# A change to a kernel

A Trainium2 kernel in Tile. Each change is traced through the code before it is run; then its result is given, and at the end why.

## The inputs

From the reference program:

~~~python
kernel_name = 'mk_perceiver_d1_seqx_r2_5fee95'
~~~

The reference program's inputs, by name, type and shape:

~~~text
x: float32 [32, 64, 512]
ctx_1024: float32 [32, 1601, 512]
mask_BxS2_bk0: bool [32, 1601]
L0_xattn_rms_scale: float32 [512]
L0_xattn_q_w: float32 [4, 512, 128]
L0_xattn_kv_w: float32 [2, 1, 512, 128]
L0_xattn_out_w: float32 [4, 128, 512]
L0_attn_WQ: float32 [512, 512]
L0_attn_WK: float32 [512, 512]
L0_attn_WV: float32 [512, 512]
L0_attn_WO: float32 [512, 512]
L0_ffn_W_fc: float32 [2048, 512]
L0_ffn_ln_w: float32 [2048]
L0_ffn_ln_b: float32 [2048]
L0_ffn_W_proj: float32 [512, 2048]
~~~

## The kernel

This version passes the check below. Parts that the changes do not touch are left out, as marked.

~~~python
from contextlib import ExitStack
import numpy as np
import concourse.bass as bass
import concourse.tile as tile
from concourse import mybir
from concourse._compat import with_exitstack
from concourse.masks import make_identity
F32 = mybir.dt.float32
I32 = mybir.dt.int32
F32R = mybir.dt.float32r
U8 = mybir.dt.uint8
AF = mybir.ActivationFunctionType
ALU = mybir.AluOpType
AX = mybir.AxisListType
PSUM = bass.MemoryType.PSUM
P = 128
B, T, D = 32, 64, 512
S = 1601
NT = B * T // P
DC = D // P
NH, HD = 4, 128
MASK_FILL = -2.3819763e38
HEADS, DK = 16, 32
CAUSAL_FILL = -3.0e38
FF = 2048
GA = 2
GT = 4
FC = FF // P
NC = -(-S // P)
NQ = NH * T
SPANS = [(0, 3 * P), (3 * P, 3 * P), (6 * P, 3 * P), (9 * P, S - 9 * P)]
HALVES = [7] * 4 + [6] * 7 + [5] * 6 + [4] * 5 + [3] * 5 + [2] * 4 + [1]
def paired():
    order = []
    for odd in (1, 0):
        of = [r for r in range(B) if HALVES[r] % 2 == odd]
        half = len(of) // 2
        order += [(of[k], of[-1 - k]) for k in range(half)]
    kinds = [(HALVES[r], HALVES[q]) for r, q in order]
    turn = [(7, 1), (7, 3), (5, 3), (5, 5), (6, 4), (4, 4), (6, 2)]
    return [r for kind in turn for pair, k in zip(order, kinds) if k == kind for r in pair]
ORDER = paired()
CAP = [HALVES[r] for r in ORDER]
PAIRS = list(zip(CAP[::2], CAP[1::2]))
# ... lines 45 to 47 left out
TABLE = [WHOLE.index(PART.get(k, k)) for k in PAIRS]
SKIP = [(sum(PART.get(k, k)) - sum(k)) // 2 for k in PAIRS]
# ... lines 50 to 52 left out
def perceiver_kernel(ctx: ExitStack, tc: tile.TileContext, a: dict, out: bass.AP):
# ... lines 54 to 57 left out
    const = ctx.enter_context(tc.tile_pool(name="const", bufs=1))
    xpool = ctx.enter_context(tc.tile_pool(name="xres", bufs=1))
    small = ctx.enter_context(tc.tile_pool(name="small", bufs=4))
    norm = ctx.enter_context(tc.tile_pool(name="norm", bufs=2))
# ... lines 62 to 65 left out
    neghalf = const.tile([P, HEADS], F32, name="neghalf")
    nc.vector.memset(neghalf, -0.5)
    xs = [xpool.tile([P, D], F32, tag=f"x{t}", name=f"x{t}") for t in range(NT)]
    bank = const.tile([P, 4, FF], F32, name="bank")
    attention_weights = {
        k: bank[:, i].rearrange("p (c d) -> p c d", d=D) for i, k in enumerate(("WQ", "WK", "WV", "WO"))
    }
    qT_all = bank.rearrange("p c (s h t) -> p (c s) h t", h=NH, t=T)
    def centred(src, gain, eps, name):
        stats = small.tile([P, 6], F32, tag="stats", name=f"stats_{name}")
        nc.vector.bn_stats(stats, src)
        mv = small.tile([P, 2], F32, tag="mv", name=f"mv_{name}")
        nc.vector.bn_aggr(mv, stats)
        rs = small.tile([P, 1], F32, tag="rs", name=f"rs_{name}")
        nc.vector.tensor_scalar(rs, mv[:, 1:2], gain, eps, ALU.mult, ALU.add)
        nc.gpsimd.tensor_tensor(rs, rs, neghalf[:, 0:1], ALU.pow)
# ... lines 82 to 87 stand in the diff
    turned_probs = wo.rearrange("p h (k q) -> p (h k) q", q=P)
    ints = const.tile([1, B + 1], I32, name="ints")
    with ExitStack() as st:
        q1 = st.enter_context(tc.tile_pool(name="q1", bufs=1))
        q2 = st.enter_context(tc.tile_pool(name="q2", bufs=2))
        q4 = st.enter_context(tc.tile_pool(name="q4", bufs=4))
        qs_t = st.enter_context(tc.tile_pool(name="qs_t", bufs=2, space=PSUM))
        qs_q = st.enter_context(tc.tile_pool(name="qs_q", bufs=4, space=PSUM))
        qs_r = st.enter_context(tc.tile_pool(name="qs_r", bufs=1, space=PSUM))
        wq = q1.tile([P, DC, NH, HD], F32, name="wq")
        scale1 = q1.tile([P, DC], F32, name="scale1")
        qcos = q1.tile([P, T], F32, name="qcos")
        qsin = q1.tile([P, T], F32, name="qsin")
        m8 = q1.tile([P, B, NC], U8, name="m8")
# ... lines 102 to 104 left out
        def fetch(t):
            raws[t] = q4.tile([P, D], F32, tag="xraw", name=f"xraw_{t}")
# ... lines 107 to 126 left out
        nc.vector.tensor_scalar(scale1, scale1, 1.0, None, ALU.add)
        def query_input(g):
            xT = q2.tile([P, DC, 2 * P], F32, tag="xT", name=f"xT_{g}")
            for i in range(2):
                t = 2 * g + i
                xn = centred(raws.pop(t), 1.0 + 1e-6, 1e-11, f"q{t}")
                tp = qs_t.tile([P, DC, P], F32, tag="tp", name=f"tpq_{t}")
                for c in range(DC):
                    nc.tensor.transpose(tp[:, c, :], xn[:, c * P : (c + 1) * P], ident)
                nc.scalar.copy(xT[:, :, i * P : (i + 1) * P], tp)
                if t + 4 < NT:
                    fetch(t + 4)
            return xT
        def queries(g, xT):
            for h in range(NH):
                ps = qs_q.tile([P, 4, T], F32, tag="q", name=f"q_{g}_{h}")
                for c in range(DC):
                    nc.tensor.matmul(
                        ps.rearrange("p b t -> p (b t)"),
                        wq[:, c, h, :],
                        xT[:, c, :],
# ... lines 148 to 150 left out
                t = q2.tile([P, 4, T], F32, tag="rt", name=f"rtq_{g}_{h}")
                u = q2.tile([P, 4, T], F32, tag="ru", name=f"ruq_{g}_{h}")
                wide = lambda v: v.unsqueeze(1).to_broadcast([v.shape[0], 4, T])
                nc.vector.tensor_tensor(t[:H], ps[H:], wide(qsin[H:]), ALU.mult)
                nc.vector.tensor_tensor(t[H:], ps[:H], wide(qsin[:H]), ALU.mult)
                nc.vector.tensor_tensor(u, ps, wide(qcos), ALU.mult)
                nc.gpsimd.tensor_tensor(qT_all[:, 4 * g : 4 * g + 4, h, :], u, t, ALU.add)
        def ranks():
            mf = q1.tile([P, B, NC], F32, name="mf")
            nc.vector.tensor_copy(mf, m8)
            halves = q1.tile([B, B, 2, NC], F32, name="halves")
            for k in range(2):
# ... lines 163 to 171 left out
                nc.vector.scalar_tensor_tensor(
                    halves[:, :, k],
# ... lines 174 to 177 left out
                    ALU.mult,
                )
            need = q1.tile([B, B], F32, name="need")
            nc.vector.tensor_reduce(need, halves.rearrange("p b k c -> p b (k c)"), AX.X, ALU.max)
            key = q1.tile([B, B], F32, name="key")
            nc.vector.scalar_tensor_tensor(key, need, float(B), table[:, 0], ALU.mult, ALU.add)
            own = q1.tile([B, B], F32, name="own")
            nc.vector.tensor_tensor(own, key, table[:, 1], ALU.mult)
            mine = q1.tile([B, 1], F32, name="mine")
            nc.vector.tensor_reduce(mine, own, AX.X, ALU.add)
            above = q1.tile([B, B], F32, name="above")
            nc.vector.tensor_scalar(above, key, mine, None, ALU.is_gt)
            rank = q1.tile([B, 1], F32, name="rank")
            nc.vector.tensor_reduce(rank, above, AX.X, ALU.add)
# ... lines 192 to 203 left out
        xT = query_input(0)
        for c in range(DC):
            (nc.gpsimd if c % 2 else nc.vector).tensor_scalar(
                wq[:, c], wq[:, c], scale1[:, c : c + 1], None, ALU.mult
            )
        for g in range(B // 4):
            after = query_input(g + 1) if g + 1 < B // 4 else None
            queries(g, xT)
            if g == 0:
                ranks()
                for c in range(DC):
                    nc.gpsimd.tensor_scalar(
                        wkv[:, c], wkv[:, c], scale1[:, c : c + 1], None, ALU.mult
                    )
            xT = after
# ... lines 219 to 221 left out
    def sequence(i, engine=mybir.EngineType.SP):
        return nc.values_load(
            ints[:, i : i + 1],
            engines=[engine],
            min_val=0,
            max_val=B - 1,
            skip_runtime_bounds_check_because="a permutation of the sequences, made by ranking them",
        )
    def cross_last():
# ... lines 231 to 233 left out
        p1 = st.enter_context(tc.tile_pool(name="p1", bufs=1))
# ... lines 235 to 239 left out
        ps_pt = st.enter_context(tc.tile_pool(name="ps_pt", bufs=2, space=PSUM))
        ps_m = st.enter_context(tc.tile_pool(name="ps_m", bufs=2, space=PSUM))
# ... lines 242 to 247 left out
        def parts(p):
            n, m = PAIRS[p]
            return (0, n * T), (n * T, m * T)
        def load(p):
# ... lines 252 to 254 left out
            for j in range(tiles(p)):
                nats[p, j] = natp.tile([P, D], F32, tag="nat", name=f"nat_{p}_{j}")
            for s, (v, (at, n)) in enumerate(zip(vals, parts(p))):
                src = a["ctxT"][bass.ds(v, 1)].rearrange("b (c p) s -> p (b c) s", p=P)
                nc.sync.dma_start(ct[:, :, at : at + n], src[:, :, S - n :])
                done = 0
                while done < n:
                    j, row = divmod(at + done, P)
                    w = min(P - row, n - done)
                    src = mem[bass.ds(v, 1), S - n + done : S - n + done + w, :]
                    nc.sync.dma_start(
                        nats[p, j][row : row + w, :], src.rearrange("b s d -> (b s) d")
                    )
                    done += w
                nc.sync.dma_start(
                    m8[:, at : at + n], a["mask"][bass.ds(v, 1), S - n :].to_broadcast([P, n])
                )
                nc.sync.dma_start(
                    xs[p][s * T : (s + 1) * T, :], a["x"][bass.ds(v, 1)].rearrange("b t d -> (b t) d")
# ... lines 274 to 289 left out
        def square(p, j):
            if j == 0:
                mss[p] = small.tile([P, WIN], F32, tag="ms", name=f"ms_{p}")
            sq = p1.tile([P, D], F32, tag="sq", name=f"sq_{p}_{j}")
            nc.scalar.activation(
                sq, nats.pop((p, j)), AF.Square, accum_out=mss[p][:, j : j + 1]
            )
        def inverse_rms(p):
            n = tiles(p)
            r = small.tile([P, WIN], F32, tag="rstd", name=f"rstd_{p}")
            nc.vector.tensor_scalar(r[:, :n], mss.pop(p)[:, :n], 1.0 / D, 1e-6, ALU.mult, ALU.add)
            nc.gpsimd.tensor_tensor(r[:, :n], r[:, :n], neghalf[:, :n], ALU.pow)
            rstds[p] = r
            bias = p2.tile([P, N], F32, tag="bias", name=f"bias_{p}")
            nc.gpsimd.tensor_scalar(
                bias[:, : n * P], m8s.pop(p)[:, : n * P], -1.0, -MASK_FILL, ALU.add, ALU.mult
            )
            biases[p] = bias
        def project(p, j):
            if j == 0:
                kvs[p] = late3.tile([P, WIN, 2, HD], F32, tag="kv", name=f"kv_{p}")
            ps = ps_kv.tile([P, 2, HD], F32, tag="kv", name=f"kvp_{p}_{j}")
# ... lines 312 to 319 left out
            nc.scalar.activation(kvs[p][:, j], ps, AF.Copy, scale=rstds[p][:, j : j + 1])
        def rotate(p):
            n, at = tiles(p), SKIP[p]
            kn = kvs[p][:, :n, 0]
            co, si = (tabs[p][:, k, at : at + n] for k in range(2))
            t = p1.tile([P, WIN, HD], F32, tag="rt", name=f"rt_{p}")
            kr = p2.tile([P, WIN, HD], F32, tag="kr", name=f"kr_{p}")
            nc.gpsimd.tensor_tensor(kr[:, :n], kn, co, ALU.mult)
            nc.vector.tensor_tensor(t[:, :n, :H], kn[:, :, H:], si[:, :, H:], ALU.mult)
            nc.vector.tensor_tensor(t[:, :n, H:], kn[:, :, :H], si[:, :, :H], ALU.mult)
            nc.gpsimd.tensor_tensor(kr[:, :n], kr[:, :n], t[:, :n], ALU.add)
            krs[p] = kr
        def turn_keys(p):
            n, kr = tiles(p), krs.pop(p)
            kT = p2.tile([P, N], F32, tag="kT", name=f"kT_{p}")
            for j0 in range(0, n, 4):
                m = min(4, n - j0)
                tp = ps_m.tile([P, 4 * P], F32, tag="mm", name=f"kt_{p}_{j0}")
                for j in range(m):
                    nc.tensor.transpose(tp[:, j * P : (j + 1) * P], kr[:, j0 + j, :], ident)
                nc.vector.tensor_copy(kT[:, j0 * P : (j0 + m) * P], tp[:, : m * P])
            kTs[p] = kT
        def logits(p, s):
            if s == 0:
                probs[p] = late3.tile([P, 2, N], F32, tag="pr", name=f"pr_{p}")
                tops[p] = small.tile([P, 2, 2], F32, tag="top", name=f"top_{p}")
            at, n = parts(p)[s]
            cols = slice(at, at + n)
            for k in range(2):
                ps = ps_lg.tile([P, 512], F32, tag="lg", name=f"lgp_{p}_{s}_{k}")
# ... lines 350 to 356 left out
                nc.vector.tensor_tensor_reduce(
# ... lines 358 to 362 left out
                    ALU.add,
# ... lines 364 to 366 left out
            nc.vector.tensor_scalar(tops[p][:, s], tops[p][:, s], -1.0, None, ALU.mult)
        def exponentials(p, s):
            if s == 0:
                tots[p] = small.tile([P, 2, 2], F32, tag="tot", name=f"tot_{p}")
            at, n = parts(p)[s]
# ... lines 372 to 386 left out
        def turn_probs(p):
            n, pr = tiles(p), probs.pop(p)
            pT = late2.tile([P, WIN, NQ], F32, tag="pT", name=f"pT_{p}")
            for j in range(0, n, 2):
                m = min(2, n - j)
                tp = ps_pt.tile([P, 2, NQ], F32, tag="pt", name=f"pt_{p}_{j}")
                for l in range(m):
                    at = slice((j + l) * P, (j + l + 1) * P)
# ... lines 395 to 399 left out
        def attend(p, pT):
            kv = kvs.pop(p)
            encT = late2.tile([P, NH, 2, T], F32, tag="encT", name=f"encT_{p}")
            encs = [ps_m.tile([P, NQ], F32, tag="mm", name=f"enc_{p}_{s}") for s in range(2)]
            for s, (at, n) in enumerate(parts(p)):
                done = 0
# ... lines 406 to 421 left out
            o = ps_m.tile([P, D], F32, tag="mm", name=f"xo_{p}")
# ... lines 423 to 436 left out
        for p in range(NT + 2):
            now, last, old = p < NT, 0 < p <= NT, p > 1
            n = tiles(p) if now else 0
            ahead = tiles(p + 1) if p + 1 < NT else 0
# ... lines 441 to 485 left out
        cross_out(NT - 1)
        st.close()
    def cross_all():
# ... lines 489 to 495 left out
        p1 = st.enter_context(tc.tile_pool(name="p1", bufs=1))
        ps_kv = st.enter_context(tc.tile_pool(name="ps_kv", bufs=3, space=PSUM))
        ps_lg = st.enter_context(tc.tile_pool(name="ps_lg", bufs=2, space=PSUM))
        ps_m = st.enter_context(tc.tile_pool(name="ps_m", bufs=2, space=PSUM))
# ... lines 500 to 503 left out
        def load_wide(b, k):
            s0, w = SPANS[k]
            ct = ctp.tile([P, DC, SPANS[-1][1]], F32, tag="ct", name=f"ct_{b}_{k}")
            src = a["ctxT"][b].rearrange("(c p) s -> p c s", p=P)
            nc.sync.dma_start(ct[:, :, :w], src[:, :, s0 : s0 + w])
            cts[b, k] = ct
        def load_long(b, c0):
            ids = range(c0, min(NC, c0 + 2))
            nat = natp.tile([P, 2, D], F32, tag="nat", name=f"nat_{b}_{c0}")
            if rows(ids[-1]) == P:
                src = mem[b, c0 * P : (ids[-1] + 1) * P, :]
                nc.sync.dma_start(nat, src.rearrange("(c p) d -> p c d", p=P))
# ... lines 516 to 518 left out
        def squares(b, c0):
            if c0 == 0:
                msqs[b] = small.tile([P, NC], F32, tag="msq", name=f"msq_{b}")
                rstds[b] = small.tile([P, NC], F32, tag="rstd", name=f"rstd_{b}")
            nat = nats.pop((b, c0))
            for j, c in enumerate(range(c0, min(NC, c0 + 2))):
                n = rows(c)
                sq = p1.tile([P, D], F32, tag="sq", name=f"sq_{b}_{c}")
                nc.scalar.activation(
                    sq[:n], nat[:n, j, :], AF.Square, accum_out=msqs[b][:n, c : c + 1]
                )
        def inverse_rms(b, c0, c1):
            n = rows(c1 - 1) if c1 - c0 == 1 else P
            m, r = msqs[b][:n, c0:c1], rstds[b][:n, c0:c1]
            nc.vector.tensor_scalar(r, m, 1.0 / D, 1e-6, ALU.mult, ALU.add)
            nc.gpsimd.tensor_tensor(r, r, neghalf[:n, : c1 - c0], ALU.pow)
# ... lines 535 to 542 left out
        for t in range(NT):
            nc.scalar.dma_start(xs[t], x_in[t * P : (t + 1) * P, :])
# ... lines 545 to 547 left out
        nc.gpsimd.tensor_scalar(bias, m8, -1.0, -MASK_FILL, ALU.add, ALU.mult)
        def keys(b, k):
# ... lines 550 to 552 left out
            ps = ps_kv.tile([P, 512], F32, tag="kv", name=f"pk_{b}_{k}")
# ... lines 554 to 557 left out
            t = p2.tile([P, SPANS[-1][1]], F32, tag="rt", name=f"rt_{b}_{k}")
            u = p2.tile([P, SPANS[-1][1]], F32, tag="ru", name=f"ru_{b}_{k}")
            at = slice(s0, s0 + w)
            nc.vector.tensor_tensor(t[:H, :w], ps[H:, :w], ksin[H:, at], ALU.mult)
            nc.vector.tensor_tensor(t[H:, :w], ps[:H, :w], ksin[:H, at], ALU.mult)
            nc.vector.tensor_tensor(u[:, :w], ps[:, :w], kcos[:, at], ALU.mult)
            nc.gpsimd.tensor_tensor(kTs[b][:, at], u[:, :w], t[:, :w], ALU.add)
        def values(b, k):
# ... lines 566 to 568 left out
            ct = cts.pop((b, k))
            ps = ps_kv.tile([P, 512], F32, tag="kv", name=f"pv_{b}_{k}")
# ... lines 571 to 574 left out
            vT = p2.tile([P, SPANS[-1][1]], F32, tag="vT", name=f"vT_{b}_{k}")
            nc.scalar.copy(vT[:, :w], ps[:, :w])
            vTs[b, k] = vT
        def values_turned(b, k):
            vT, v, r = vTs.pop((b, k)), vs[b], rstds[b]
            tp = ps_m.tile([P, 4, HD], F32, tag="mm", name=f"vt_{b}_{k}")
            c0 = SPANS[k][0] // P
            ids = range(c0, c0 + 3 if k < 3 else NC)
            for j, c in enumerate(ids):
                n = rows(c)
                nc.tensor.transpose(tp[:n, j, :], vT[:, j * P : j * P + n], ident)
            nc.vector.tensor_tensor(
                v[:, c0 : c0 + 3, :],
                tp[:, :3, :],
                r[:, c0 : c0 + 3].unsqueeze(2).to_broadcast([P, 3, HD]),
                ALU.mult,
            )
            if k == 3:
                n = rows(NC - 1)
                nc.scalar.activation(
                    v[:n, NC - 1, :], tp[:n, 3, :], AF.Copy, scale=r[:n, NC - 1 : NC]
                )
        def logits(b):
            qT = qT_all[:, b].rearrange("p h t -> p (h t)")
            kT, r = kTs.pop(b), rstds.pop(b)
            mx = p2.tile([P, 2, NQ], F32, tag="mx", name=f"mx_{b}")
            lgs[b] = []
            for c0 in range(0, NC, 2):
                ps = ps_lg.tile([P, 2, NQ], F32, tag="lg", name=f"ps_{b}_{c0}")
                lg = lgp.tile([P, 2, NQ], F32, tag="lg", name=f"lg_{b}_{c0}")
                ids = range(c0, min(NC, c0 + 2))
                for j, c in enumerate(ids):
# ... lines 607 to 610 left out
                for j, c in enumerate(ids):
                    n = rows(c)
                    nc.vector.tensor_scalar(
# ... lines 614 to 617 left out
                        ALU.mult,
                        ALU.add,
# ... lines 620 to 623 left out
                elif c0 > 2:
                    nc.vector.tensor_tensor(mx[:n, :m], mx[:n, :m], lg[:n, :m], ALU.max)
                lgs[b].append(lg)
            nc.vector.tensor_tensor(mx[:, 0], mx[:, 0], mx[:, 1], ALU.max)
            mxs[b] = mx
        def exponentials(b):
            mx = mxs.pop(b)
            tp = ps_m.tile([P, 2, P], F32, tag="mm", name=f"mt_{b}")
            for j in range(2):
                nc.tensor.transpose(tp[:, j, :], mx[:, 0, j * P : (j + 1) * P], ident)
            top = small.tile([P, 2], F32, tag="top", name=f"top_{b}")
            nc.vector.tensor_reduce(top, tp, AX.X, ALU.max)
            diag = p1.tile([P, 2, P], F32, tag="diag", name=f"diag_{b}")
            for j in range(2):
                nc.vector.tensor_scalar(diag[:, j, :], ident, top[:, j : j + 1], None, ALU.mult)
            mb = ps_m.tile([P, NQ], F32, tag="mm", name=f"mb_{b}")
            nc.tensor.matmul(mb, ones, diag.rearrange("p j q -> p (j q)"), start=True, stop=True)
            for i, lg in enumerate(lgs[b]):
# ... lines 642 to 644 left out
                nc.vector.tensor_tensor(
                    part, part, mb[:n].unsqueeze(1).to_broadcast([n, m, NQ]), ALU.subtract
                )
                nc.scalar.activation(part, part, AF.Exp)
        def attend(b):
            lg, v = lgs.pop(b), vs.pop(b)
# ... lines 651 to 657 left out
            nc.gpsimd.tensor_tensor(tot, lg[0], lg[1], ALU.add)
            for i in range(2, len(lg)):
                m = min(2, NC - 2 * i)
                n = rows(2 * i + m - 1)
                nc.gpsimd.tensor_tensor(tot[:n, :m], tot[:n, :m], lg[i][:n, :m], ALU.add)
            nc.gpsimd.tensor_tensor(tot[:, 0], tot[:, 0], tot[:, 1], ALU.add)
            sums = ps_m.tile([P, NQ], F32, tag="mm", name=f"sums_{b}")
            nc.tensor.matmul(sums, ones, tot[:, 0], start=True, stop=True)
            inv = p2.tile([P, NQ], F32, tag="inv", name=f"inv_{b}")
            nc.vector.reciprocal(inv, sums)
# ... lines 668 to 670 left out
            nc.vector.tensor_tensor(
# ... lines 672 to 674 left out
                ALU.mult,
            )
        def cross_out(t):
            encT = encTs.pop(t)
            o = ps_m.tile([P, D], F32, tag="mm", name=f"xo_{t}")
# ... lines 680 to 683 left out
            nc.vector.tensor_tensor(xs[t], o, xs[t], ALU.add)
        squares(0, 0)
        squares(0, 2)
# ... lines 687 to 691 left out
        for c0 in range(4, NC, 2):
            squares(0, c0)
        inverse_rms(0, 4, NC - 1)
        inverse_rms(0, NC - 1, NC)
        for b in range(B):
            ahead = list(range(0, NC, 2)) if b + 1 < B else []
            for k in range(4):
                if b + 1 < B:
                    for c0 in ahead[2 * k : 2 * k + 2]:
# ... lines 701 to 703 left out
                if b + 1 < B:
                    load_wide(b + 1, k)
                    for c0 in ahead[2 * k : 2 * k + 2]:
                        squares(b + 1, c0)
# ... lines 708 to 723 left out
        cross_out(NT - 1)
        st.close()
    W_fc = lambda j: a["W_fcT"][j // 4 * P : (j // 4 + 1) * P, j % 4 * D : (j % 4 + 1) * D]
    W_proj = lambda j: a["W_projT"][j * P : (j + 1) * P, :]
    pieces = [W_fc(j) for j in range(FC)] + [W_proj(j) for j in range(FC)]
    absums = const.tile([P, 2 * FC], F32, name="absums")
    thr = const.tile([P, 2, 2], F32, name="thr")
    def load_piece(pool, j, why):
        r = pool.tile([P, D], F32, tag="raw", name=f"raw_{why}_{j}")
        nc.sync.dma_start(r, pieces[j])
        return r
    def magnitude(j, r):
        nc.vector.tensor_reduce(
            absums[:, j : j + 1], r, AX.X, ALU.add, apply_absolute_value=True
        )
    def thresholds(psum):
        one = small.tile([P, 2], F32, tag="absone", name="absone")
        nc.vector.tensor_reduce(
            one, absums.rearrange("p (k j) -> p k j", k=2), AX.X, ALU.add
        )
        tot = psum.tile([P, D], F32, tag="mm", name="abstot")
        nc.tensor.matmul(tot[:, 0:2], ones, one, start=True, stop=True)
        nc.vector.tensor_scalar(thr[:, 0], tot[:, 0:2], 0.5 / (FF * D), 0.5e-6, ALU.mult, ALU.add)
        nc.vector.tensor_scalar(thr[:, 1], thr[:, 0], -1.0, None, ALU.mult)
    def compare(pool, j, w):
        r, k = load_piece(pool, j, "q"), j // FC
        nc.vector.tensor_scalar(w, r, thr[:, 1, k : k + 1], None, ALU.is_lt)
        nc.vector.scalar_tensor_tensor(
            w, r, thr[:, 0, k : k + 1], w.bitcast(F32), ALU.is_gt, ALU.subtract
        )
    def halves(hi, lo, src):
        nc.vector.tensor_copy(hi, src)
        nc.vector.tensor_tensor(lo, src, hi.bitcast(F32), ALU.subtract)
    def rest(store, measured):
        st = ExitStack()
        fw = st.enter_context(tc.tile_pool(name="fw", bufs=1))
        wf = fw.tile([P, DC, FF], F32R, name="wf")
        wp = fw.tile([P, FC, D], F32R, name="wp")
        lnw = fw.tile([P, FC], F32, name="lnw")
        lnb = fw.tile([P, FC], F32, name="lnb")
        sums = fw.tile([P, 2, D], F32, name="sums")
        lnp = fw.tile([P, FC, 4], F32R, name="lnp")
        pick = fw.tile([4, 2, P], F32, name="pick")
        nc.scalar.dma_start(lnw, a["ln_w"])
        nc.scalar.dma_start(lnb, a["ln_b"])
        nc.scalar.dma_start(pick, a["pick"])
        Wwb = wkv.rearrange("p c k h -> p (c k h)").rearrange("p (k d) -> p k d", k=2)
        def sides(psum, tag, pool, s_tag):
            ps = psum.tile([P, D], F32, tag=tag, name="sides")
            for c in range(FC):
                nc.tensor.matmul(
                    ps[:4], lnp[:, c, :], wp[:, c, :], start=(c == 0), stop=(c == FC - 1)
                )
            side = pool.tile([P, D], F32, tag=s_tag, name="side")
            nc.vector.tensor_copy(side[:4], ps[:4])
            def spread():
                for k in range(2):
                    ps = psum.tile([P, D], F32, tag=tag, name=f"spread_{k}")
                    nc.tensor.matmul(ps, pick[:, k, :], side[:4], start=True, stop=True)
                    nc.scalar.copy(Wwb[:, k], ps)
            return spread
        first = [fw.tile([P, DC, GT * P], F32R, name=f"fx{k}_0") for k in ("h", "l")]
        so_far = [None, None]
        def slot(n):
            return bank[:, n % FC // 4, n % 4 * D : (n % 4 + 1) * D]
        def ffn_input(t):
            return centred(xs[t], 1.0, 1e-5, f"f{t}")
        def ffn_turned(t, xn, to, ps_t, t_tag):
            tp = ps_t.tile([P, DC, P], F32, tag=t_tag, name=f"ftp_{t}")
# ... lines 793 to 800 stand in the diff
                for c in range(DC):
                    nc.tensor.matmul(
                        ps,
                        wf[:, c, cols],
                        part[:, c, :],
                        start=(i == 0 and c == 0),
                        stop=(i == 1 and c == DC - 1),
                    )
            g = slot(n)
# ... lines 810 to 821 stand in the diff
            done = self_attention(sa, wf, wp, first, ffn_input, ffn_turned, hidden, sides, measured)
        feed_forward(st, wp, lnw, Wwb, sums, first, slot, ffn_input, ffn_turned, hidden, done, store)
        st.close()
    def self_attention(st, wf, wp, first, ffn_input, ffn_turned, hidden, sides, measured):
        raw = st.enter_context(tc.tile_pool(name="raw", bufs=2))
        p1 = st.enter_context(tc.tile_pool(name="a1", bufs=1))
        p2 = st.enter_context(tc.tile_pool(name="a2", bufs=2))
        ps_m = st.enter_context(tc.tile_pool(name="as_m", bufs=3, space=PSUM))
        ps_s = st.enter_context(tc.tile_pool(name="as_s", bufs=1, space=PSUM))
        ps_o = st.enter_context(tc.tile_pool(name="as_o", bufs=1, space=PSUM))
        ws = attention_weights
        cmask = p1.tile([P, T], F32, name="cmask")
        nc.sync.dma_start(cmask, a["cmask"])
        pT = turned_probs
        nc.gpsimd.memset(pT, 0.0)
        if not measured:
            for j in range(2 * FC):
# ... lines 839 to 846 stand in the diff
                tp = ps_m.tile([P, DC, P], F32, tag="mm", name=f"atp_{g}_{t}")
                for c in range(DC):
                    nc.tensor.transpose(tp[:, c, :], xn[:, c * P : (c + 1) * P], ident)
                nc.scalar.copy(xT[:, :, t * P : (t + 1) * P], tp)
            return xT
        made = {}
        def heads(g, xT, order=range(6)):
            QT = p2.tile([P, DC, GA * P], F32, tag="QT", name=f"QT_{g}")
            KT = p2.tile([P, DC, GA * P], F32, tag="KT", name=f"KT_{g}")
            V = p2.tile([P, GA, D], F32, tag="V", name=f"V_{g}")
            made[g] = QT, KT, V
            def turned(w, dst, m0, copy):
                ps = ps_m.tile([P, 2, GA * P], F32, tag="mm", name=f"a{w}_{g}_{m0}")
                for m in range(2):
                    for c in range(DC):
                        nc.tensor.matmul(
                            ps[:, m, :],
                            ws[w][:, c, (m0 + m) * P : (m0 + m + 1) * P],
                            xT[:, c, :],
# ... lines 866 to 868 left out
                copy(dst[:, m0 : m0 + 2, :], ps)
            def values(i):
                ps = ps_m.tile([P, D], F32, tag="mm", name=f"aV_{g}_{i}")
                for c in range(DC):
                    nc.tensor.matmul(
                        ps,
                        xT[:, c, i * P : (i + 1) * P],
                        ws["WV"][:, c, :],
                        start=(c == 0),
                        stop=(c == DC - 1),
                    )
                nc.scalar.copy(V[:, i, :], ps)
            for k in order:
                if k % 3 == 0:
                    turned("WQ", QT, 2 * (k // 3), nc.scalar.copy)
                elif k % 3 == 1:
                    turned("WK", KT, 2 * (k // 3), nc.vector.tensor_copy)
# ... lines 886 to 896 stand in the diff
            s = p1.tile([P, HEADS, T], F32, tag="s", name=f"s_{i}")
            cols = slice(t * P, (t + 1) * P)
            sc = ps_s.tile([P, 4, DC, P], F32, tag="sc", name=f"sc_{i}")
            for m in range(DC):
                for r in range(4):
                    part = slice(r * DK, (r + 1) * DK)
                    nc.tensor.matmul(
                        sc[:, r, m, :], QT[part, m, cols], KT[part, m, cols], start=True, stop=True
                    )
            for b in range(2):
                half = slice(b * T, (b + 1) * T)
                nc.vector.scalar_tensor_tensor(
                    s[half],
# ... lines 910 to 912 left out
                    ALU.mult,
                    ALU.add,
                )
            mx = small.tile([P, HEADS], F32, tag="amx", name=f"amx_{i}")
            nc.vector.tensor_reduce(mx, s, AX.X, ALU.max)
            nc.gpsimd.tensor_tensor(
                s, s, mx.unsqueeze(2).to_broadcast([P, HEADS, T]), ALU.subtract
# ... lines 920 to 922 left out
        def normalise(i, s):
            tot = small.tile([P, HEADS], F32, tag="atot", name=f"atot_{i}")
            nc.vector.tensor_reduce(tot, s, AX.X, ALU.add)
            nc.vector.reciprocal(tot, tot)
            nc.vector.tensor_tensor(
                s, s, tot.unsqueeze(2).to_broadcast([P, HEADS, T]), ALU.mult
            )
        def turn(i, s):
            pairs = s.rearrange("p (j e) k -> p j (e k)", e=2)
            into = pT.rearrange("p (j e) q -> p j e q", e=2)
            for j in range(0, HEADS // 2, 4):
                tp = ps_m.tile([P, 4, P], F32, tag="mm", name=f"aptp_{i}_{j}")
                for k in range(4):
                    nc.tensor.transpose(tp[:, k, :], pairs[:, j + k, :], ident)
                for b in range(2):
                    half = slice(b * T, (b + 1) * T)
                    for e in range(2):
                        eng = nc.vector.tensor_copy if e else nc.scalar.copy
                        eng(into[half, j : j + 4, e, half], tp[e * T : (e + 1) * T, :, half])
        def mix(i):
            V, t = made[i // GA][2], i % GA
# ... lines 944 to 951 left out
                        start=True,
                        stop=True,
                    )
            oT = p1.tile([P, DC, P], F32, tag="aoT", name=f"aoT_{i}")
            nc.scalar.copy(oT, po)
            return oT
        def self_out(i, oT):
            ps = ps_m.tile([P, D], F32, tag="mm", name=f"aout_{i}")
            for c in range(DC):
                nc.tensor.matmul(
                    ps, oT[:, c, :], ws["WO"][:, c, :], start=(c == 0), stop=(c == DC - 1)
                )
            nc.vector.tensor_tensor(xs[i], ps, xs[i], ALU.add)
# ... lines 965 to 1005 stand in the diff
        ft = st.enter_context(tc.tile_pool(name="ft", bufs=3))
        fq = st.enter_context(tc.tile_pool(name="fq", bufs=2))
        ps_m = st.enter_context(tc.tile_pool(name="fs_m", bufs=2, space=PSUM))
        ps_t = st.enter_context(tc.tile_pool(name="fs_t", bufs=2, space=PSUM))
        ps_y = st.enter_context(tc.tile_pool(name="fs_y", bufs=GT, space=PSUM))
        second = [fx.tile([P, DC, GT * P], F32R, name=f"fx{k}_1") for k in ("h", "l")]
        inputs = [first, second]
        G = NT // GT
        last = G * FC
        stats = {}
        def measure(g):
            ps = ps_t.tile([P, D], F32, tag="tp", name=f"fst_{g}")
            for t in range(GT):
                for k in range(2):
                    i = k * GT + t
                    nc.tensor.matmul(
                        ps[:, i : i + 1],
                        sums[:, k, t * P : (t + 1) * P],
                        ones[:, 0:1],
                        start=True,
                        stop=True,
                    )
            m = small.tile([P, 2, GT], F32, tag="fm", name=f"fm_{g}")
            nc.vector.tensor_scalar(
                m, ps[:, : 2 * GT].rearrange("p (k t) -> p k t", k=2), 1.0 / FF, None, ALU.mult
            )
            rs = small.tile([P, GT], F32, tag="frs", name=f"frs_{g}")
            nc.vector.tensor_tensor(rs, m[:, 0], m[:, 0], ALU.mult)
            nc.vector.tensor_tensor(rs, m[:, 1], rs, ALU.subtract)
            nc.vector.tensor_scalar(rs, rs, 0.0, 1e-5, ALU.max, ALU.add)
            nc.gpsimd.tensor_tensor(rs, rs, neghalf[:, :GT], ALU.pow)
# ... lines 1037 to 1058 stand in the diff
                    y,
                    part[:, t, :],
                    wp[:, c, :],
# ... lines 1062 to 1100 stand in the diff
        max_val=1,
        skip_runtime_bounds_check_because="the result of a comparison",
    )
    def store_ranked(t):
        for i in (2 * t, 2 * t + 1):
            half = slice(i % 2 * T, i % 2 * T + T)
            queue, engine = nc.sync, mybir.EngineType.SP
            if t >= NT - GT and i % 2:
                queue, engine = nc.scalar, mybir.EngineType.Activation
            put = queue.dma_start(
                out[bass.ds(sequence(i, engine), 1)].rearrange("b t d -> (b t) d"), xs[t][half, :]
            ).ins
            tc.declare_no_dep(put, group="stores", reason="each sequence is stored once, by its rank")
            tc.add_to_no_dep_group("stores", put)
    def store_plain(t):
        nc.sync.dma_start(out2[t * P : (t + 1) * P, :], xs[t])
# ... lines 1117 to 1129 left out
def rotations(k):
    at = np.concatenate([np.arange(S - n * T, S) for n in k])
    t = np.stack(rotary(at)).reshape(2, -1, P, HD).transpose(2, 0, 1, 3)
# ... lines 1133 to 1141 left out
def constants():
# ... lines 1143 to 1146 left out
    made = {
# ... lines 1148 to 1157 left out
    return {n: np.ascontiguousarray(v, dtype=np.float32) for n, v in made.items()}
def kernel(**inputs):
    import concourse.bacc as bacc
    from concourse.bass_utils import run_bass_kernel_spmd
    given = {n: np.asarray(v) for n, v in inputs.items()}
# ... lines 1163 to 1175 left out
    arrays["ln_w"] = given["L0_ffn_ln_w"].reshape(FC, P).T
    arrays["ln_b"] = given["L0_ffn_ln_b"].reshape(FC, P).T
# ... lines 1178 to 1184 left out
    out = nc.dram_tensor("out_0_dram", (B, T, D), F32, kind="ExternalOutput").ap()
# ... lines 1186 to 1189 left out
~~~

## The check

Each version is built for the chip and then run in the instruction-level simulator with its race detector on. The run must end, and the outputs must be finite and agree with the reference within bounds. A version can fail by a data race, a semaphore race, a deadlock, NaN or inf, wrong values, a read of memory that it has not written, or a refusal by the build. The simulator fills memory that was never written with NaN and refuses most reads of bytes that still belong to an earlier tile. Tile gives a tile its slot at its first write; tiles of one tag take their slots in the order in which the code first writes them, while other ready work may be reordered; a deadlock over slots is found when the kernel is built.

## Change 1, to the kernel above

~~~diff
--- before.py
+++ after.py
@@ -82,6 +82,39 @@
         xn = norm.tile([P, D], F32, tag="xn", name=f"xn_{name}")
         nc.vector.tensor_scalar(xn, src, mv[:, 0:1], rs, ALU.subtract, ALU.mult)
         return xn
+    def spreads(srcs, eps, name):
+        made = []
+        for k, src in enumerate(srcs):
+            stats = small.tile([P, 6], F32, tag="stats", name=f"stats_{name}_{k}")
+            nc.vector.bn_stats(stats, src)
+            mv = small.tile([P, 2], F32, tag="mv", name=f"mv_{name}_{k}")
+            nc.vector.bn_aggr(mv, stats)
+            rs = small.tile([P, 1], F32, tag="rs", name=f"rs_{name}_{k}")
+            nc.vector.tensor_scalar(rs, mv[:, 1:2], eps, None, ALU.add)
+            nc.gpsimd.tensor_tensor(rs, rs, neghalf[:, 0:1], ALU.pow)
+            made.append((src, mv, rs, f"{name}_{k}"))
+        return made
+    def apply(made):
+        xns = []
+        for src, mv, rs, name in made:
+            xn = norm.tile([P, D], F32, tag="xn", name=f"xn_{name}")
+            nc.vector.tensor_scalar(xn, src, mv[:, 0:1], rs, ALU.subtract, ALU.mult)
+            xns.append(xn)
+        return xns
+    Engine = mybir.EngineType
+    def in_order(begin, kinds=(Engine.PE, Engine.DVE, Engine.Activation, Engine.Pool)):
+        before = {}
+        for ins in nc.cur_bb.bb.instructions[begin:]:
+            if ins.engine not in kinds or isinstance(ins, mybir.BassTileRelease):
+                continue
+            if ins.engine in before:
+                tc.add_manual_dep(
+                    ins,
+                    before[ins.engine],
+                    mybir.DependencyInfo(mybir.DependencyClass.NoSync, mybir.DependencyReason.DATA),
+                    reason="in order",
+                )
+            before[ins.engine] = ins.name
     H = HD // 2
     wkv = const.tile([P, DC, 2, HD], F32, name="wkv")
     wo = const.tile([P, NH, D], F32, name="wo")
@@ -793,8 +826,9 @@
             for c in range(DC):
                 nc.tensor.transpose(tp[:, c, :], xn[:, c * P : (c + 1) * P], ident)
             at = slice(t % GT * P, (t % GT + 1) * P)
-            halves(to[0][:, :, at], to[1][:, :, at], tp)
-        def hidden(n, fx, ps_m, m_tag, squares, sq_tag, adder):
+            nc.scalar.copy(to[0][:, :, at], tp)
+            nc.vector.tensor_tensor(to[1][:, :, at], tp, to[0][:, :, at].bitcast(F32), ALU.subtract)
+        def hidden(n, fx, ps_m, m_tag, squares, sq_tag):
             cols = slice(n % FC * P, (n % FC + 1) * P)
             ps = ps_m.tile([P, GT * P], F32, tag=m_tag, name=f"fh_{n}")
             for i, part in enumerate(fx):
@@ -810,12 +844,14 @@
             nc.scalar.activation(g, ps, AF.Gelu)
             sq = squares.tile([P, D], F32, tag=sq_tag, name=f"fsq_{n}")
             nc.scalar.activation(sq, g, AF.Square)
-            if n % FC == 0:
-                so_far[:] = g, sq
-            else:
-                nc.gpsimd.tensor_tensor(sums[:, 0], so_far[0], g, ALU.add)
-                adder.tensor_tensor(sums[:, 1], so_far[1], sq, ALU.add)
-                so_far[:] = sums[:, 0], sums[:, 1]
+            def add():
+                if n % FC == 0:
+                    so_far[:] = g, sq
+                else:
+                    nc.gpsimd.tensor_tensor(sums[:, 0], so_far[0], g, ALU.add)
+                    nc.vector.tensor_tensor(sums[:, 1], so_far[1], sq, ALU.add)
+                    so_far[:] = sums[:, 0], sums[:, 1]
+            return add
         with ExitStack() as sa:
             for k, src in enumerate((lnw, lnb)):
                 halves(lnp[:, :, 2 * k], lnp[:, :, 2 * k + 1], src)
@@ -839,8 +875,8 @@
                 magnitude(j, load_piece(raw, j, "g"))
         def piece_of(j):
             return wf[:, j // 4, j % 4 * D : (j % 4 + 1) * D] if j < FC else wp[:, j - FC, :]
-        def centred_group(g):
-            return [centred(xs[g * GA + t], 1.0, 1e-5, f"a{g}_{t}") for t in range(GA)]
+        def group_spreads(g):
+            return spreads([xs[g * GA + t] for t in range(GA)], 1e-5, f"a{g}")
         def turned_group(g, xns):
             xT = p1.tile([P, DC, GA * P], F32, tag="xT", name=f"axT_{g}")
             for t, xn in enumerate(xns):
@@ -886,11 +922,16 @@
                 else:
                     values(k // 3)
                 yield
+        adds = []
         def first_hidden():
             for n in range(12):
-                hidden(n, first, ps_m, "mm", raw, "raw", nc.vector)
+                adds.append(hidden(n, first, ps_m, "mm", raw, "raw"))
                 if n % 2:
                     yield
+        def add_up():
+            for add in adds:
+                add()
+            adds.clear()
         def exponentials(i):
             g, t = divmod(i, GA)
             QT, KT, _ = made[g]
@@ -965,41 +1006,59 @@
         ends = [0, 2, 4, 6, 8, 10, 12, 14, 16, 19, 22, 25, 28, 30, 32]
         chores = {i: range(*ends[i : i + 2]) for i in range(NT - 2)}
         groups = NT // GA
-        xT = turned_group(0, centred_group(0))
+        xT = turned_group(0, apply(group_spreads(0)))
+        begin = len(nc.cur_bb.bb.instructions)
         for k, _ in enumerate(heads(0, xT, (0, 1, 3, 4, 2, 5))):
             if k == 0:
-                xns = centred_group(1)
+                xns = apply(group_spreads(1))
             if k == 3:
                 s = exponentials(0)
         thresholds(ps_m)
         xT = turned_group(1, xns)
-        xns = None
+        sp = fsp = None
         for i in range(NT):
             g, t = divmod(i, GA)
+            ahead = g + 2 < groups
+            k = (i - 5) // 2
+            begun = list(chores.get(i, ()))
             if t == 0:
                 steps = heads(g + 1, xT) if g + 1 < groups else first_hidden()
             next(steps)
             normalise(i, s)
+            add_up()
             next(steps)
-            if t == 0 and g + 2 < groups:
-                xns = centred_group(g + 2)
             turn(i, s)
+            add_up()
+            if t == 0:
+                if 5 < i < 13:
+                    xns = apply(fsp)
+                if ahead:
+                    sp = group_spreads(g + 2)
+            else:
+                if ahead:
+                    axns = apply(sp)
+                if 4 < i < 12:
+                    fsp = spreads([xs[k]], 1e-5, f"f{k}")
+            for j in begun[2:]:
+                compare(raw, j, piece_of(j))
             next(steps)
+            if t == 0:
+                if 5 < i < 13:
+                    ffn_turned(k, xns[0], first, ps_m, "mm")
+            elif ahead:
+                xT = turned_group(g + 2, axns)
             oT = mix(i)
             if i + 1 < NT:
                 s = exponentials(i + 1)
+            else:
+                spread()
+            add_up()
             self_out(i, oT)
-            for j in chores.get(i, ()):
+            for j in begun[:2]:
                 compare(raw, j, piece_of(j))
-            if t == GA - 1 and g + 2 < groups:
-                xT = turned_group(g + 2, xns)
-            if i in (5, 7, 9, 11):
-                k = (i - 5) // 2
-                ffn_turned(k, ffn_input(k), first, ps_m, "mm")
             if i == NT - 2:
                 spread = sides(ps_m, "mm", raw, "raw")
-            if i == NT - 1:
-                spread()
+        in_order(begin)
         return 12
     def feed_forward(st, wp, lnw, Wwb, sums, first, slot, ffn_input, ffn_turned, hidden, done, store):
         fx = st.enter_context(tc.tile_pool(name="fx", bufs=1))
@@ -1037,22 +1096,38 @@
             nmr = small.tile([P, GT], F32, tag="fnmr", name=f"fnmr_{g}")
             nc.vector.scalar_tensor_tensor(nmr, m[:, 0], -1.0, rs, ALU.mult, ALU.mult)
             stats[g] = rs, nmr
+        def biased(g, t):
+            x = xs[g * GT + t]
+            nc.gpsimd.tensor_tensor(x, x, Wwb[:, 1], ALU.add)
         def others(g, t):
             x = xs[g * GT + t]
-            nc.gpsimd.tensor_tensor(x, x, Wwb[:, 1], ALU.add)
             nc.vector.scalar_tensor_tensor(
                 x, Wwb[:, 0], stats[g][1][:, t : t + 1], x, ALU.mult, ALU.add
             )
+        def finish(g, t):
+            i = g * GT + t
+            nc.vector.scalar_tensor_tensor(
+                xs[i], ys[t], stats[g][0][:, t : t + 1], xs[i], ALU.mult, ALU.add
+            )
+            store(i)
         def split(n):
             c = n % FC
-            hi = ft.tile([P, GT, P], F32R, tag="hTh", name=f"hTh_{n}")
-            lo = ft.tile([P, GT, P], F32R, tag="hTl", name=f"hTl_{n}")
+            at = n - (last - 8)
+            if 0 <= at < 4:
+                hi, lo = (f[:, at].rearrange("p (t q) -> p t q", q=P) for f in first)
+            elif at == 7:
+                hi, lo = (f[:, 0].rearrange("p (t q) -> p t q", q=P) for f in second)
+            else:
+                hi = ft.tile([P, GT, P], F32R, tag="hTh", name=f"hTh_{n}")
+                lo = ft.tile([P, GT, P], F32R, tag="hTl", name=f"hTl_{n}")
             g = slot(n).rearrange("p (t q) -> p t q", q=P)
             w = lnw[:, c : c + 1]
-            nc.vector.tensor_scalar(hi, g, w, None, ALU.mult)
+            if n < 10:
+                nc.scalar.activation(hi, g, AF.Copy, scale=w)
+            else:
+                nc.vector.tensor_scalar(hi, g, w, None, ALU.mult)
             nc.vector.scalar_tensor_tensor(lo, g, w, hi.bitcast(F32), ALU.mult, ALU.subtract)
             return hi, lo
-        inputs_at = {n: GT + k for k, n in enumerate((0, 2, 4, 6, 11, 14, 17, 20, 27, 30, 33, 36))}
         def product(y, t, c, parts):
             for i, part in enumerate(parts):
                 nc.tensor.matmul(
@@ -1062,39 +1137,48 @@
                     start=(c == 0 and i == 0),
                     stop=(c == FC - 1 and i == 1),
                 )
-        made, ys, waiting = done, None, []
-        ahead = [split(0), split(1)]
-        for n in range(last):
+        inputs_at = {n: GT + k for k, n in enumerate((0, 2, 4, 6, 11, 14, 17, 20, 27, 30, 33, 36))}
+        made, waiting = done, []
+        begin = len(nc.cur_bb.bb.instructions)
+        parts = {n: split(n) for n in range(2)}
+        for n in range(last - 8):
             g, c = divmod(n, FC)
             if c == 0:
                 ys = [ps_y.tile([P, D], F32, tag="y", name=f"y_{g}_{t}") for t in range(GT)]
             if made < last and (n >= 8 or n % 2 == 0):
-                hidden(made, inputs[made // FC % 2], ps_m, "mm", fq, "sq", nc.vector)
+                hidden(made, inputs[made // FC % 2], ps_m, "mm", fq, "sq")()
                 made += 1
-            if n + 2 < last:
-                ahead.append(split(n + 2))
-            if n == last - 2:
-                for t in range(GT):
-                    product(ys[t], t, c, ahead[0])
-                    product(ys[t], t, c + 1, ahead[1])
-            elif n < last - 1:
-                parts = ahead.pop(0)
-                for t in range(GT):
-                    product(ys[t], t, c, parts)
+            if n + 2 < last - 8:
+                parts[n + 2] = split(n + 2)
+            if last - 13 <= n < last - 9:
+                parts[n + 5] = split(n + 5)
+            for t in range(GT):
+                product(ys[t], t, c, parts[n])
+            del parts[n]
             if c == 8:
                 measure(g)
             if 10 <= c < 10 + GT:
+                biased(g, c - 10)
                 others(g, c - 10)
+            if g == G - 1 and c < GT:
+                biased(g, c)
             for t, xn in waiting:
                 ffn_turned(t, xn, inputs[t // GT % 2], ps_t, "tp")
             waiting = [(inputs_at[n], ffn_input(inputs_at[n]))] if n in inputs_at else []
             if c == FC - 1:
                 for t in range(GT):
-                    i = g * GT + t
-                    nc.vector.scalar_tensor_tensor(
-                        xs[i], ys[t], stats[g][0][:, t : t + 1], xs[i], ALU.mult, ALU.add
-                    )
-                    store(i)
+                    finish(g, t)
+        for n in range(last - 8, last):
+            if n not in parts:
+                parts[n] = split(n)
+        for t in range(GT):
+            for c in range(FC - 8, FC):
+                if t == 0 and c == FC - 4:
+                    measure(G - 1)
+                product(ys[t], t, c, parts[last - FC + c])
+            others(G - 1, t)
+            finish(G - 1, t)
+        in_order(begin, (Engine.Pool,))
     fits = nc.values_load(
         ints[:, B:],
         min_val=0,
~~~

### Trace

1. Hunks in order.
- New helpers `spreads`, `apply` (small tags stats/mv/rs, 4 slots; norm tag xn, 2 slots) and `in_order` (NoSync edges per engine).
- `ffn_turned`: the hi copy moves to ScalarE reading PSUM `tp`; `hidden` returns a deferred `add` over `sums`, `so_far`, `sq`.
- `centred_group` becomes `group_spreads`.
- `first_hidden` queues adds and `add_up` runs them; `sq` is in tag "raw", 2 slots.
- The attention loop is reordered (xn, xT, raw, mm with 3 slots) and `in_order` covers PE, DVE, ACT, Pool.
- `biased` and `finish` are split out; `split` writes into `first`/`second` or ft tags (3 slots each).
- The feed-forward loop runs to `last - 8`, then a tail; `in_order` covers Pool only.

2. `spreads`: `tensor_scalar(rs, mv[:,1:2], eps, None, ALU.add)` equals the old gain 1.0 times variance plus eps. `stats`, `mv` and `rs` are written before they are read.

3. Which `xs[k]` does the FFN input use? NT=16, groups=8.
- i=5: t=1, k=0, `fsp = spreads([xs[0]])`.
- i=6: t=0, k=(6-5)//2=0, `apply(fsp)`, `ffn_turned(0)`.
- i=7 and 8 give k=1; i=11 and 12 give k=3.
All four quarters of `first` are written by i=12, and `first_hidden` starts at i=14. `self_out(k)` ran at i=k, earlier.

4. Small and norm slots.
- At i=6 the live mv/rs are `fsp` (one), consumed by `apply` before `group_spreads(5)` makes two: three of four at most.
- xn: i=6 writes one, read by `ffn_turned` in the same trip.
- i=7 writes two (`axns`), read by `turned_group` in the same trip.
- In the prologue, group 1's xns need group 0's slots, whose transposes precede `begin`.
Every release comes earlier in program order than the write that needs it.

5. Tag xT, 1 slot. At t=1 `turned_group(g+2)` follows the sixth `next(steps)`, so all six `heads(g+1)` steps reading the old xT are traced. In the prologue `turned_group(1)` follows all of `heads(0)`. QT/KT/V have 2 slots. Group g+1 replaces g-1, whose last reader `mix(2g-1)` precedes it.

6. Can tag "raw" deadlock with deferred adds? `chores` covers i=0..13 only.
- i=14, first `next`: n=0,1 write sq0, sq1 into both slots. `add_up` after `normalise`: add0 stores `so_far = g, sq`, add1 reads sq0 and sq1 on DVE, which frees both.
- Second `next`: sq2, sq3, added after `turn`.
- Third `next`: sq4, sq5, added before `self_out`.
- `sides` then writes `side` in a raw slot, and it stays live until `spread()` in i=15.

7. i=15 has one raw slot free, because `side` holds the other.
- First `next`: sq6 takes the free slot, and sq7 needs another.
- add6 frees sq6. It is traced after `normalise(15)`, so its DVE position is after normalise.
- `normalise(15, s)` depends on `exponentials(15)`, traced in i=14, whose ACT Exp precedes these instructions. So normalise and add6 can run without sq7.
- Order on ACT: gelu6, sq6, gelu7, sq7. sq7 waits on add6's DVE instruction, which waits on normalise, sq6 and add5's `sums`. No cycle.

8. Second `next` of i=15.
- ACT order: gelu8, sq8, gelu9, sq9, then `turn(15)`'s scalar copies (e=0).
- sq8 takes sq7's slot after add7, which precedes `turn` on DVE.
- sq9 needs a slot. The two holders are sq8 and `side`.
- sq8 is released by add8, `nc.vector.tensor_tensor(sums[:, 1], so_far[1], sq, ...)`, traced after `turn(i, s)`. `in_order` puts it behind all of turn's DVE copies.
- `side` is released by the `spread()` matmuls, behind turn's transposes, hidden 10 and 11, and `mix(15)` on PE.

9. Do turn's DVE copies depend on its ACT copies, which sit behind sq9? For j=0 the traced order is b=0,e=0 ACT; b=0,e=1 DVE; b=1,e=0 ACT; b=1,e=1 DVE. All read one tile `tp` of [P,4,P] fp32, 2 KiB, one bank. The ACT copy reads partitions 0-63 and the DVE copy 64-127. The Trainium skill, "PSUM — Partial Sum Buffer", states that different quadrants of one bank may be accessed together, so the hardware needs no edge. Tile's bank overlap tracker, however, serializes any same-bank pair of two engines within one tensor. The DVE copy (b=0,e=1) therefore waits on the ACT copy (b=0,e=0) traced before it.

10. The cycle:
- sq9 (ACT) needs a raw slot;
- the slot needs add8 (DVE);
- add8 follows turn's DVE copies by `in_order`;
- those follow turn's first ACT copy by the bank edge;
- that copy follows sq9 by `in_order` on ACT.
The other exit is `side`. `spread()` follows `mix(15)` on PE, and mix reads `pT`, which the same ACT copies write; its matmul operands are left out, but hidden 10 and 11 also take mm slots that `tp` tiles hold until those copies finish. With three mm slots, tp0 and tp1 stay held, ps10 takes the third and waits for gelu10 behind sq9, and ps11 never gets a slot. PE never reaches `spread`. Both holders are blocked.

11. Does the direction of the manual edge matter? `add_manual_dep(ins, before_name)` has the later instruction depend on the earlier, as the reason "in order" says. The reverse would contradict data edges and also cycle. In i=14 both slots were free for sq2 and sq3, so the fault first arises at i=15. The passing code added inside `hidden`, for hidden 8 and 9 ahead of `turn`, which let sq8 be freed before sq9 needed its slot.

12. Feed-forward, briefly. last=64, and the loop runs n=0..55.
- `made` reaches 16 after n=6 and then equals n+9 after trip n, so hidden 63 is made at n=55.
- Group 3 inputs sit in `second`. `first` was last read by hidden 47 at n=39, before splits 56..59 write it at n=51..54.
- `slot(56)` was made at n=48.
- In the tail, 60, 61, 62 take the three ft slots, free after the products at n=55. Split 63 writes `second` after hidden 63.
- `measure(3)` follows hidden 63. `biased(3, c)` runs at n=48..51 after the inputs at n≤36, and c≥10 is never reached for g=3, so the bias is added once.
Nothing here fails.

13. Correction to step 12: hidden m is made at trip m-8, so `made` is n+9 after trip n, hidden 63 is made at n=55 and hidden 47 at n=39; these agree. `slot(n+16)` is rewritten at trip n+8, after `split(n)` at trip n-2.

14. The slot cycle on tag "raw" at i=15 holds on every schedule, because `in_order` fixes ACT, DVE and PE. Its one weak link is the same-bank edge in step 9; if that tracker worked by quadrant, the DVE copies would still proceed for j=0 and j=4 and add8 would run. On the stated behaviour the build should find a deadlock.

Verdict before the run: it deadlocks (chance of passing: 27 in 100).

### Result

The version deadlocked.

~~~text
DeadlockException: Deadlock detected!
Tile mv_f8_5963 (needed by I-5964, InstBNStatsAggregate from kernel.py::78) is waiting for a slot of tag 'mv' of pool 'small' (bufs=4); all of that tag's slots are held by mv_f4_5649, mv_f5_5703, mv_f6_5757, mv_f7_5811.
Tile stats_f12_6505 (needed by I-6506, InstBNStats from kernel.py::76) is waiting for a slot of tag 'stats' of pool 'small' (bufs=4); all of that tag's slots are held by stats_f10_6193, stats_f11_6287, stats_f8_5961, stats_f9_6059.
Tile fsq_9_5500 (needed by I-5501, InstActivation from kernel.py::846) is waiting for a slot of tag 'raw' of pool 'raw' (bufs=2); all of that tag's slots are held by fsq_8_5488, side_5444.
Tile fh_11_5536 (needed by I-5537, InstMatmult from kernel.py::836) is waiting for a slot of tag 'mm' of pool 'as_m' (bufs=3); all of that tag's slots are held by aptp_15_0_5502, aptp_15_4_5511, fh_10_5524.
If the tiles on a line above must be live at the same time, raise bufs= for their tag or give some of them another tag.
  line 1270, in kernel: with tile.TileContext(nc) as tc:
~~~

## Trying a fix

Steps 8 to 10 found this cycle: fsq_9 waits while fsq_8 and side_5444 hold tag 'raw', and fh_11 waits behind aptp_15_0, aptp_15_4 and fh_10. The repair must put add8 ahead of turn's DVE copies.

~~~diff
--- before.py
+++ after.py
@@ -1028,6 +1028,6 @@
             add_up()
             next(steps)
+            add_up()
             turn(i, s)
-            add_up()
             if t == 0:
                 if 5 < i < 13:
~~~

The square of hidden 8 is now freed by an add that needs nothing from turn, so the square of hidden 9 gets its slot and turn's copies follow. Hidden 11 still waits for add10, which follows only turn's DVE copies if the hidden lines of mix use no DVE. The stats and mv waits look downstream, since feed-forward releases precede their writes. A second fault hidden by this one is the main risk. Chance of passing: 80 in 100.

The patched version passed the check.

The run confirms that the swap cures the slot cycle for the check; the patched version was not run on a chip. "The repair must" is too strong: moving `side` out of tag "raw" is another place to mend. "follows only turn's DVE copies" omits that add10 also waits for sq10 and add9's `sums`, and rested on left-out lines of `mix`. Given up: turn's DVE copies now stand behind the DVE adds of that step's second `next`, at i=14 too.

## Why change 1 failed

A tile waits while every slot of its tag is held, as the message says, so at least one holder must be freed without waiting on work queued behind the write that needs the slot. `in_order(begin)` fixes that queueing. Before the change `side` shared "raw" too, but `hidden` added each square itself, those of hidden 8 and 9 ahead of `turn`, and no `in_order` pinned the engines.

On a chip. The build stops while the instructions are being ordered, so no program exists and nothing reaches a chip.

The trace in hindsight. Steps 8 to 10 decided it: the holders that steps 8 and 10 named are those the message lists. The result settles step 14's doubt only so far: the cycle closed, though the message does not name the same-bank edge of step 9. It also agrees with step 11's reading of the manual edge, inferred from the reason string. Steps 7 and 10 rested partly on left-out lines (the Exp in `exponentials`, the operands of `mix`). The trace named no second fault, and the feed-forward code of steps 12 and 13 stands as it was in the patched version, which passed.

To carry over. When a change defers the reader that frees a tile or pins an engine's order, count the tag's slots on every trip, the last included, subtracting long-lived tiles borrowed into that tag. For each write that finds no slot, check that at least one holder is freed by instructions that do not depend on that write or on work queued behind it.
